# A change to a kernel

A Trainium2 kernel in raw Bass for eight cores. Each change is traced through the code before it is run; then its result is given, and at the end why.

## The inputs

From the reference program:

~~~python
kernel_name = 'mk_seq_postln_d1_jaxref_2048_823dc1'
def setup_inputs(seed: int = 0):
    np.random.seed(seed)
    _w = jnp.asarray
    def _L0_attn_setup():
        import jax, jax.numpy as jnp
        import numpy as np
        import math
        B, T, DIM, NH = (2, 2048, 2048, 16)
        HD = DIM // NH
        def rotate_half(x):
            h = x.shape[-1] // 2
            return jnp.concatenate([-x[..., h:], x[..., :h]], axis=-1)
        def rope_tables(t_len, rot_dim, base=10000.0, dtype=jnp.float32):
            inv_freq = 1.0 / base ** (jnp.arange(0, rot_dim, 2, dtype=dtype) / rot_dim)
            t = jnp.arange(t_len, dtype=dtype)
            ang = jnp.einsum('i,j->ij', t, inv_freq)
            return (jnp.sin(ang), jnp.cos(ang))
        def apply_rope(q, k, sin, cos):
            h = q.shape[-1] // 2
            q1, q2 = (q[..., :h], q[..., h:])
            k1, k2 = (k[..., :h], k[..., h:])
            sin = sin[None, None]
            cos = cos[None, None]
            q1r = q1 * cos + rotate_half(q1) * sin
            k1r = k1 * cos + rotate_half(k1) * sin
            return (jnp.concatenate([q1r, q2], axis=-1), jnp.concatenate([k1r, k2], axis=-1))
        key = jax.random.key(seed)
        ks = jax.random.split(key, 5)
        s = 1.0 / math.sqrt(DIM)
        return {'x': jax.random.normal(ks[0], (B, T, DIM), jnp.float32), 'wq': jax.random.normal(ks[1], (DIM, DIM), jnp.float32) * s, 'wk': jax.random.normal(ks[2], (DIM, DIM), jnp.float32) * s, 'wv': jax.random.normal(ks[3], (DIM, DIM), jnp.float32) * s, 'wo': jax.random.normal(ks[4], (DIM, DIM), jnp.float32) * s}
    _L0_attn_in = _L0_attn_setup()
    def _L0_ffn_setup():
        import jax, jax.numpy as jnp
        import numpy as np
        DIM = 2048
        HID = 5632
        ZERO_POINT = 128.0
        def _qlinear(x, wq, scale):
            W = (wq.astype(jnp.float32) - ZERO_POINT) * scale[:, None]
            return jnp.einsum('bsd,hd->bsh', x, W)
        key = jax.random.key(seed)
        ks = jax.random.split(key, 7)
        B, S = (4, 2048)
        sg = jax.random.uniform(ks[1], (HID,)) * (0.02 / np.sqrt(DIM)) + 0.0001
        su = jax.random.uniform(ks[3], (HID,)) * (0.02 / np.sqrt(DIM)) + 0.0001
        sd = jax.random.uniform(ks[5], (DIM,)) * (0.02 / np.sqrt(HID)) + 0.0001
        return {'x': jax.random.normal(ks[0], (B, S, DIM), dtype=jnp.float32), 'wq_gate': jax.random.randint(ks[2], (HID, DIM), 0, 256, dtype=jnp.int32), 's_gate': sg, 'wq_up': jax.random.randint(ks[4], (HID, DIM), 0, 256, dtype=jnp.int32), 's_up': su, 'wq_down': jax.random.randint(ks[6], (DIM, HID), 0, 256, dtype=jnp.int32), 's_down': sd}
    _L0_ffn_in = _L0_ffn_setup()
    _d = {
        "L0_attn_x": _L0_attn_in["x"],
        "L0_attn_wq": _L0_attn_in["wq"],
        "L0_attn_wk": _L0_attn_in["wk"],
        "L0_attn_wv": _L0_attn_in["wv"],
        "L0_attn_wo": _L0_attn_in["wo"],
        "L0_ffn_wq_gate": _L0_ffn_in["wq_gate"],
        "L0_ffn_s_gate": _L0_ffn_in["s_gate"],
        "L0_ffn_wq_up": _L0_ffn_in["wq_up"],
        "L0_ffn_s_up": _L0_ffn_in["s_up"],
        "L0_ffn_wq_down": _L0_ffn_in["wq_down"],
        "L0_ffn_s_down": _L0_ffn_in["s_down"],
    }
    _x0 = _d["L0_attn_x"]
    _d["L0_attn_x"] = jax.random.normal(jax.random.fold_in(jax.random.key(seed), 1), (8, 2048, 2048), dtype=_x0.dtype)
    del _x0
    return _d
~~~

## The kernel

This version passes the check below. Parts that the changes do not touch are left out, as marked.

~~~python
import math
import numpy as np
import ml_dtypes
import concourse.bass as bass
import concourse.mybir as mybir
from concourse.bass_utils import run_bass_kernel_spmd
F32 = mybir.dt.float32
BF16 = mybir.dt.bfloat16
I32 = mybir.dt.int32
AF = mybir.ActivationFunctionType
AL = mybir.AluOpType
bfdt = ml_dtypes.bfloat16
T = 2048
D = 2048
NH = 16
HD = 128
HID = 5632
NT = 16
NDI = 16
NHT = 44
NG = 11
NM = 4 * NH
NU = 8 * NM
C_SHIFT = 24.0
ASCL = 1.0 / math.sqrt(HD)
EPS = 1e-5
ARENA_F32_COLS = 53120
KB = 1024
OFF_XT = 0
OFF_WO = 64 * KB
OFF_QT = 96 * KB
OFF_KT = 104 * KB
OFF_V = 112 * KB
OFF_VTS = 120 * KB
OFF_W = 124 * KB
OFF_P = 144 * KB
OFF_COS = 160 * KB
OFF_GTB = 164 * KB
OFF_RT1 = 168 * KB
OFF_RT2 = 172 * KB
OFF_ACC = 176 * KB
OFF_ACCB = 184 * KB
OFF_LROW = 186 * KB
OFF_RB = 190 * KB
OFF_YST = 194 * KB
NW = 5
NP = 8
OFF_YTB = 0
OFF_WOB = 32 * KB
OFF_X1T = 96 * KB
OFF_GU = 128 * KB
OFF_X1O = (192 * KB, 152 * KB)
OFF_XRS = 160 * KB
OFF_ROU = 176 * KB
OFF_HT = 0
OFF_GS = 88 * KB
OFF_R = 88 * KB
OFF_WD = 152 * KB
OFF_SD = 168 * KB
OFF_RR = 176 * KB
OFF_XC = 192 * KB
OFF_C = 204 * KB
OFF_ONB = OFF_C
OFF_SG = OFF_C + 256
OFF_SU = OFF_C + 432
OFF_LQ = OFF_C + 624
OFF_RLQ = OFF_C + 656
OFF_BST = OFF_C + 704
OFF_MV = OFF_C + 896
OFF_SDV = OFF_C + 912
OFF_RS = OFF_C + 920
OFF_NM = OFF_C + 928
OFF_BS2 = OFF_C + 1024
OFF_MV2 = OFF_C + 2560
OFF_SD2 = OFF_C + 2688
OFF_RS2 = OFF_C + 2752
OFF_NM2 = OFF_C + 2816
def build_program():
    nc = bass.Bass("TRN2", target_bir_lowering=False)
    x_h = nc.dram_tensor("x", [T, D], F32, kind="ExternalInput").ap()
    xT_h = nc.dram_tensor("xT", [D, T], F32, kind="ExternalInput").ap()
    wq_h = nc.dram_tensor("wq_c", [NH, 128, D], F32, kind="ExternalInput").ap()
    wk_h = nc.dram_tensor("wk_c", [NH, 128, D], F32, kind="ExternalInput").ap()
    wv_h = nc.dram_tensor("wv_c", [NH, 128, D], F32, kind="ExternalInput").ap()
    wo_h = nc.dram_tensor("wo_T", [D, D], F32, kind="ExternalInput").ap()
    wg_h = nc.dram_tensor("wg_c", [NHT, 128, 2048], I32, kind="ExternalInput").ap()
    wu_h = nc.dram_tensor("wu_c", [NHT, 128, 2048], I32, kind="ExternalInput").ap()
    wd_h = nc.dram_tensor("wd_c", [4 * NG, 128, 2048], I32, kind="ExternalInput").ap()
    sg_h = nc.dram_tensor("sg_c", [128, NHT], F32, kind="ExternalInput").ap()
    su_h = nc.dram_tensor("su_c", [128, NHT], F32, kind="ExternalInput").ap()
    sd_h = nc.dram_tensor("sd_b", [128, 2048], F32, kind="ExternalInput").ap()
    out_h = nc.dram_tensor("out", [T, D], F32, kind="ExternalOutput").ap()
    y_sp = nc.dram_tensor("y_sp", [NH, 128, T], BF16, kind="Internal").ap()
    rl_sp = nc.dram_tensor("rl_sp", [NM, 512], F32, kind="Internal").ap()
    x1f = nc.dram_tensor("x1f", [T, D], F32, kind="Internal").ap()
    x1b = nc.dram_tensor("x1b", [T, D], BF16, kind="Internal").ap()
    r_sp = nc.dram_tensor("r_sp", [T // 2, D], F32, kind="Internal").ap()
# ... lines 98 to 105 left out
    AB = nc.alloc_sbuf_tensor("AB", [128, ARENA_F32_COLS], F32)
    PS = nc.alloc_psum_tensor("PS", [128, 4096], F32)
    ps_ap = PS.ap()
    def f32(off_b, p, cols):
        return AB.ap()[0:p, off_b // 4: off_b // 4 + cols]
    def bf16(off_b, p, cols):
        return AB.ap()[0:p, off_b // 4: off_b // 4 + cols // 2].bitcast(BF16)
    def bank(b, n=1):
        return ps_ap[:, b * 512:(b + n) * 512]
    XT = bf16(OFF_XT, 128, NDI * 2048)
    QT = [bf16(OFF_QT + i * 4096, 128, 2048) for i in range(2)]
    KT = [bf16(OFF_KT + i * 4096, 128, 2048) for i in range(2)]
    V = [bf16(OFF_V + i * 4096, 128, 2048) for i in range(2)]
    VTS = bf16(OFF_VTS, 128, 2048)
    W = [bf16(OFF_W + i * 4096, 128, 2048) for i in range(NW)]
    P = [bf16(OFF_P + i * 2048, 128, 1024) for i in range(NP)]
    COS = bf16(OFF_COS, 64, 2048)
    GTB = bf16(OFF_GTB, 64, 2048)
    RT1 = bf16(OFF_RT1, 64, 2048)
    RT2 = bf16(OFF_RT2, 64, 2048)
    ACC = [f32(OFF_ACC + i * 4096, 128, 1024) for i in range(2)]
    ACCB = [bf16(OFF_ACCB + i * 1024, 128, 512) for i in range(2)]
    LROW = [f32(OFF_LROW + i * 2048, 1, 512) for i in range(2)]
    LQ = [f32(OFF_LQ + i * 16, 128, 4) for i in range(2)]
    RLQ = [f32(OFF_RLQ + i * 16, 128, 4) for i in range(2)]
    RB = [f32(OFF_RB + i * 2048, 128, 512) for i in range(2)]
    YST = [bf16(OFF_YST + i * 1024, 128, 512) for i in range(3)]
    ONB = bf16(OFF_ONB, 128, 128)
    YTB = [bf16(OFF_YTB + i * 16 * KB, 128, NH * 512) for i in range(2)]
    WO = [bf16(OFF_WO + y * 4096 if y < 8 else OFF_WOB + (y - 8) * 4096, 128, 2048) for y in range(NH)]
    X1T = bf16(OFF_X1T, 128, NDI * 1024)
    XRS = [f32(OFF_XRS + i * 8192, 128, 2048) for i in range(2)]
    ROU = [f32(OFF_ROU + i * 8192, 128, 2048) for i in range(2)]
    X1O = [f32(OFF_X1O[i], 128, 2048) for i in range(2)]
    BST = [f32(OFF_BST + i * 96, 128, 24) for i in range(2)]
    MV = [f32(OFF_MV + i * 8, 128, 2) for i in range(2)]
    SDV = [f32(OFF_SDV + i * 4, 128, 1) for i in range(2)]
    RS = [f32(OFF_RS + i * 4, 128, 1) for i in range(2)]
    NMR = [f32(OFF_NM + i * 4, 128, 1) for i in range(2)]
    HT = bf16(OFF_HT, 128, NHT * 1024)
    GW = [bf16(OFF_GU + i * 8192, 128, 2048) for i in range(3)]
    UW = [bf16(OFF_GU + i * 8192 + 4096, 128, 2048) for i in range(3)]
    GS = [f32(OFF_GS + i * 4096, 128, 1024) for i in range(2)]
    WD = [bf16(OFF_WD + i * 4096, 128, 2048) for i in range(4)]
    SDB = f32(OFF_SD, 128, 2048)
    RR = [f32(OFF_RR + i * 2048, 128, 512) for i in range(8)]
    T2 = [f32(OFF_RR + i * 8192, 128, 2048) for i in range(2)]
    XC = [f32(OFF_XC + i * 2048, 128, 512) for i in range(4)]
    R = [f32(OFF_R + i * 8192, 128, 2048) for i in range(8)]
    SGC = f32(OFF_SG, 128, NHT)
    SUC = f32(OFF_SU, 128, NHT)
    BS2 = [f32(OFF_BS2 + i * 768, 128, 192) for i in range(2)]
    MV2 = [f32(OFF_MV2 + i * 64, 128, 16) for i in range(2)]
    SD2 = [f32(OFF_SD2 + i * 32, 128, 8) for i in range(2)]
    RS2 = [f32(OFF_RS2 + i * 32, 128, 8) for i in range(2)]
    NM2 = [f32(OFF_NM2 + i * 32, 128, 8) for i in range(2)]
    def sem(name):
        return nc.alloc_semaphore(name)
    c_tab = sem("c_tab")
    xt_ld = [sem(f"xt_ld{i}") for i in range(NDI)]
    w_ld = [sem(f"w_ld{i}") for i in range(NW)]
    wo_ld = [sem(f"wo_ld{i}") for i in range(NH)]
    pe_pro = sem("pe_pro"); pe_job = sem("pe_job"); pe_s = sem("pe_s"); pe_pv = sem("pe_pv"); pe_l = sem("pe_l")
    act_pro = sem("act_pro"); act_job = sem("act_job"); act_exp = sem("act_exp"); act_l = sem("act_l")
    dve_k0 = sem("dve_k0"); dve_rp = sem("dve_rp"); dve_rope = sem("dve_rope")
    dve_acc = sem("dve_acc"); dve_r = sem("dve_r"); dve_y = sem("dve_y")
    vt_ld = [sem(f"vt_ld{i}") for i in range(4)]
    lq_ld = [sem(f"lq_ld{i}") for i in range(2)]
    rl_st = [sem(f"rl_st{i}") for i in range(2)]
    rb_ld = [sem(f"rb_ld{i}") for i in range(2)]
    y_st = [sem(f"y_st{i}") for i in range(3)]
    yt_ld = [sem(f"yt_ld{i}") for i in range(2)]
    x_ld = [sem(f"x_ld{i}") for i in range(2)]
    x1f_st = [sem(f"x1f_st{i}") for i in range(2)]
    x1b_st = [sem(f"x1b_st{i}") for i in range(2)]
    x1t_ld = [sem(f"x1t_ld{i}") for i in range(NDI)]
    pe_o = sem("pe_o")
    dve_ra = sem("dve_ra"); dve_st = sem("dve_st"); dve_ag = sem("dve_ag"); dve_rs = sem("dve_rs"); dve_nm = sem("dve_nm")
    act_sq = sem("act_sq"); act_no = sem("act_no")
    gu_ld = [sem(f"gu_ld{i}") for i in range(3)]
    wd_ld = [sem(f"wd_ld{i}") for i in range(4)]
    sd_ld = sem("sd_ld")
    xc_ld = [sem(f"xc_ld{i}") for i in range(4)]
    r_st = [sem(f"r_st{i}") for i in range(8)]
    t2_ld = [sem(f"t2_ld{i}") for i in range(2)]
    out_st = [sem(f"out_st{i}") for i in range(4)]
    pe_gu = sem("pe_gu"); pe_wd = sem("pe_wd"); pe_dn = sem("pe_dn")
    act_sil = sem("act_sil"); act_sq2 = sem("act_sq2"); act_n2 = sem("act_n2")
    dve_dq = sem("dve_dq"); dve_ht = sem("dve_ht"); dve_wq = sem("dve_wq"); dve_de = sem("dve_de"); dve_ad = sem("dve_ad")
    dve_s2 = sem("dve_s2"); dve_ag2 = sem("dve_ag2"); dve_r2 = sem("dve_r2"); dve_m2 = sem("dve_m2"); dve_n2 = sem("dve_n2")
    def job_at(s):
        return 4 + 12 * (s // 32) + (6 * (s % 32)) // 16
    def jobs_done_in(s):
        h, r = divmod(s, 32)
        if h >= NH - 1:
            return []
        return [j for j in range(12) if 6 * r <= 16 * j + 15 < 6 * r + 6]
    def l_bank(m):
        s = 8 * m + 9
        return 7 - job_at(s) % 2 if s < 32 * (NH - 1) else 6 + m % 2
    def y_stored(m, i):
        return 16 * len([q for q in range(m + 1) if q % 3 == i])
    with nc.Block() as blk:
        @blk.sync
        def _(s_):
            s_.dma_start(out=COS, in_=cos_h.ap()).then_inc(c_tab, 16)
            s_.dma_start(out=GTB, in_=g_h.ap()).then_inc(c_tab, 16)
            s_.dma_start(out=ONB, in_=ones_h.ap()).then_inc(c_tab, 16)
            s_.dma_start(out=SGC, in_=sg_h).then_inc(c_tab, 16)
            s_.dma_start(out=SUC, in_=su_h).then_inc(c_tab, 16)
            def v_transpose(hh, c):
                s_.dma_start_transpose(
                    V[hh % 2][:, c * 512:(c + 1) * 512].rearrange("p (b t) -> p b t", b=4),
                    VTS[:, c * 512:(c + 1) * 512]).then_inc(vt_ld[c], 16)
            s_.wait_ge(act_pro, 1)
            for c in range(4):
                v_transpose(0, c)
            for s in range(NU + 9):
                h, r = divmod(s, 32)
                k = s % 8
                if h < NH - 1 and r in (24, 27, 30):
                    c = (r - 24) // 3
                    s_.wait_ge(act_job, 4 + 12 * h + 8 + c + 1)
                    if h >= 1:
                        s_.wait_ge(pe_pv, 32 * h)
                    v_transpose(h + 1, c)
                if 1 <= h < NH and r == 0:
                    s_.wait_ge(act_job, 4 + 12 * h)
                    v_transpose(h, 3)
                if k == 2 and s >= 10:
                    m = (s - 10) // 8
                    s_.wait_ge(act_l, m + 1)
                    if m >= 2:
                        s_.wait_ge(dve_r, m - 1)
                    s_.dma_start(out=LQ[m % 2], in_=LROW[m % 2]).then_inc(lq_ld[m % 2], 16)
                if k == 5 and s >= 13:
                    m = (s - 13) // 8
                    s_.wait_ge(dve_r, m + 1)
                    s_.dma_start(out=rl_sp[m].rearrange("(p j) -> p j", j=4),
                                 in_=RLQ[m % 2]).then_inc(rl_st[m % 2], 16)
                if k == 6 and s >= 14:
                    m = (s - 14) // 8
                    s_.wait_ge(rl_st[m % 2], 16 * (m // 2 + 1))
                    if m >= 2:
                        s_.wait_ge(dve_y, m - 1)
                    s_.dma_start(out=RB[m % 2],
                                 in_=rl_sp[m:m + 1, :].to_broadcast([128, 512])).then_inc(rb_ld[m % 2], 16)
                if k == 0 and s >= 16:
                    m = (s - 16) // 8
                    s_.wait_ge(dve_y, m + 1)
                    s_.dma_start(out=y_sp[m // 4][:, (m % 4) * 512:(m % 4 + 1) * 512],
                                 in_=YST[m % 3]).then_inc(y_st[m % 3], 16)
                if s in (8 * 60 + 17, 8 * 61 + 17):
                    cq = (s - 497) // 8
                    s_.wait_ge(pe_job, 184)
                    for i in range(3):
                        s_.wait_ge(y_st[i], y_stored(60 + cq, i))
                    s_.dma_start(out=YTB[cq].rearrange("p (h t) -> p h t", h=NH),
                                 in_=y_sp[:, :, cq * 512:(cq + 1) * 512].rearrange("h p t -> p h t")
                                 ).then_inc(yt_ld[cq], 16)
                if s == 508:
                    s_.wait_ge(dve_rope, 5 + 2 * (NH - 1))
                    for tt in range(2):
                        s_.dma_start(out=XRS[tt], in_=x_h[tt * 128:(tt + 1) * 128, :]).then_inc(x_ld[tt], 16)
# ... lines 270 to 297 left out
            def xc_load(n):
                th, q = divmod(n, 32)
                dc, tt = divmod(q, 8)
                tg = th * 8 + tt
                s_.dma_start(out=XC[n % 4], in_=x1f[tg * 128:(tg + 1) * 128, dc * 512:(dc + 1) * 512]
                             ).then_inc(xc_ld[n % 4], 16)
# ... lines 304 to 361 left out
            def gu_load(i):
                g.dma_start(out=GW[i % 3], in_=wg_h[i % NHT]).then_inc(gu_ld[i % 3], 16)
                g.dma_start(out=UW[i % 3], in_=wu_h[i % NHT]).then_inc(gu_ld[i % 3], 16)
# ... lines 365 to 390 left out
        def _(t):
            t.wait_ge(w_ld[0], 16)
            t.wait_ge(w_ld[1], 16)
            for di in range(NDI):
                t.wait_ge(xt_ld[di], 16)
                for wi in range(2):
                    for c in range(4):
                        mm = t.matmul(bank(4 * wi + c)[:, 0:512], W[wi][:, di * 128:(di + 1) * 128],
                                      XT[:, di * 2048 + c * 512:di * 2048 + (c + 1) * 512],
                                      start=(di == 0), stop=(di == NDI - 1))
                    if di == NDI - 1:
                        mm.then_inc(pe_pro, 1)
            def job_matmul(G, wi, c, di):
                mm = t.matmul(bank(6 + G % 2)[:, 0:512], W[wi % NW][:, di * 128:(di + 1) * 128],
                              XT[:, di * 2048 + c * 512:di * 2048 + (c + 1) * 512],
                              start=(di == 0), stop=(di == NDI - 1))
                if di == NDI - 1:
                    mm.then_inc(pe_job, 1)
            t.wait_ge(w_ld[2], 16)
            t.wait_ge(dve_k0, 1)
            for G in range(4):
                if G >= 2:
                    t.wait_ge(act_job, G - 1)
                for di in range(NDI):
                    job_matmul(G, 2, G, di)
            def scores(u):
                h, m, k = u // 32, u // 8, u % 8
                if u < 2:
                    t.wait_ge(act_pro, 1)
                else:
                    t.wait_ge(act_exp, u - 1)
                if h == 0 and k == 0:
                    t.wait_ge(dve_rope, 2 + m)
                elif u % 32 == 0:
                    t.wait_ge(dve_rope, 5 + 2 * h)
                for kk in range(2):
                    mm = t.matmul(bank(2 * (u % 2) + kk)[:, 0:512],
                                  KT[h % 2][:, (2 * k + kk) * 128:(2 * k + kk + 1) * 128],
                                  QT[h % 2][:, (m % 4) * 512:(m % 4 + 1) * 512], start=True, stop=True)
                mm.then_inc(pe_s, 1)
            def key_sums(m):
                t.wait_ge(dve_acc, 8 * (m + 1))
                s = 8 * m + 9
                t.wait_ge(act_job, job_at(s) if s < 32 * (NH - 1) else 184)
                if m >= 1:
                    t.wait_ge(act_l, m)
                t.matmul(bank(l_bank(m))[:, 0:512], ONB, ACCB[m % 2], start=True, stop=True).then_inc(pe_l, 1)
            scores(0)
            for s in range(NU):
                h, r = divmod(s, 32)
                m, k = divmod(s, 8)
                if s + 1 < NU:
                    scores(s + 1)
                if k == 1 and m >= 1:
                    key_sums(m - 1)
                if h < NH - 1:
                    for f in range(6 * r, 6 * r + 6):
                        j, di = divmod(f, 16)
                        G = 4 + 12 * h + j
                        wi = 3 * (h + 1) + j // 4
                        if di == 0:
                            if j % 4 == 0:
                                t.wait_ge(w_ld[wi % NW], 16 * (wi // NW + 1))
                            t.wait_ge(act_job, G - 1)
                            if s >= 10:
                                t.wait_ge(act_l, (s - 2) // 8)
                        job_matmul(G, wi, j % 4, di)
                t.wait_ge(act_exp, s + 1)
                if k == 0:
                    if m >= 2:
                        t.wait_ge(dve_y, m - 1)
                    else:
                        t.wait_ge(dve_k0, 2)
                if m % 4 == 0 and k % 2 == 0:
                    t.wait_ge(vt_ld[k // 2], 16 * (h + 1))
                for kk in range(2):
                    mm = t.matmul(bank(4 + m % 2)[:, 0:512],
                                  V[h % 2][:, (2 * k + kk) * 128:(2 * k + kk + 1) * 128],
                                  P[s % NP][:, kk * 512:(kk + 1) * 512],
                                  start=(k == 0 and kk == 0), stop=(k == 7 and kk == 1))
                mm.then_inc(pe_pv, 1)
            key_sums(NM - 1)
            for tt in range(NT):
                if tt == 0:
                    t.wait_ge(act_exp, NU)
                elif tt == 1:
                    t.wait_ge(dve_y, NM)
                    t.wait_ge(act_l, NM)
                else:
                    t.wait_ge(dve_ra, tt - 1)
                cq = tt // 4
                if tt % 4 == 0:
                    t.wait_ge(yt_ld[cq % 2], 16 * (cq // 2 + 1))
                for y in range(NH):
                    if tt == 0:
                        t.wait_ge(wo_ld[y], 16)
                    for c in range(4):
                        mm = t.matmul(bank((tt % 2) * 4 + c)[:, 0:512],
                                      YTB[cq % 2][:, y * 512 + (tt % 4) * 128:y * 512 + (tt % 4 + 1) * 128],
                                      WO[y][:, c * 512:(c + 1) * 512],
                                      start=(y == 0), stop=(y == NH - 1))
                mm.then_inc(pe_o, 1)
            for th in range(2):
                for ht in range(NHT):
                    i = th * NHT + ht
                    par = i % 2
                    t.wait_ge(dve_dq, i + 1)
                    if i < 2:
                        t.wait_ge(dve_ra, 15 + i)
                    elif ht < 2:
# ... lines 501 to 503 left out
                    for di in range(NDI):
                        if ht == 0:
                            t.wait_ge(x1t_ld[di], 16 * (th + 1))
                        for c in range(2):
                            mm = t.matmul(bank(par * 4 + c)[:, 0:512], GW[i % 3][:, di * 128:(di + 1) * 128],
                                          X1T[:, di * 1024 + c * 512:di * 1024 + (c + 1) * 512],
                                          start=(di == 0), stop=(di == NDI - 1))
                    mm.then_inc(pe_gu, 1)
                    for di in range(NDI):
                        for c in range(2):
                            mm = t.matmul(bank(par * 4 + 2 + c)[:, 0:512], UW[i % 3][:, di * 128:(di + 1) * 128],
                                          X1T[:, di * 1024 + c * 512:di * 1024 + (c + 1) * 512],
                                          start=(di == 0), stop=(di == NDI - 1))
                    mm.then_inc(pe_gu, 1)
                def down(p, h2, tt):
                    gi = p * NG + h2 // 4
                    return t.matmul(bank(tt)[:, 0:512], HT[:, h2 * 1024 + tt * 128:h2 * 1024 + (tt + 1) * 128],
                                    WD[gi % 4][:, (h2 % 4) * 512:(h2 % 4 + 1) * 512],
                                    start=(h2 == 0), stop=(h2 == NHT - 1))
                for dc in range(4):
# ... lines 524 to 526 left out
                    for tt in range(8):
# ... lines 528 to 531 left out
                        for h2 in range(4):
                            mm = down(p, h2, tt)
                    mm.then_inc(pe_wd, 1)
                    for gq in range(1, g_tail):
                        t.wait_ge(dve_wq, p * NG + gq + 1)
                        for h2 in range(4 * gq, 4 * gq + 4):
                            for tt in range(8):
                                mm = down(p, h2, tt)
                        mm.then_inc(pe_wd, 1)
                    t.wait_ge(dve_wq, p * NG + NG)
                    for tt in range(8):
                        for h2 in range(4 * g_tail, NHT):
                            mm = down(p, h2, tt)
                        mm.then_inc(pe_dn, 1)
        @blk.scalar
        def _(sc):
            sc.wait_ge(pe_pro, 1)
            sc.copy(VTS, bank(0, 4)[:, 0:2048]).then_inc(act_pro, 1)
            for G in range(4):
                sc.wait_ge(pe_job, G + 1)
                sc.copy(QT[0][:, G * 512:(G + 1) * 512], bank(6 + G % 2)[:, 0:512]).then_inc(act_job, 1)
            def expo(u):
                sc.wait_ge(pe_s, u + 1)
                if u >= NP:
                    mo, ko = divmod(u - NP, 8)
                    sc.wait_ge(pe_pv, u - NP + 1)
                    sc.wait_ge(dve_acc, 8 * mo + max(ko, 1))
                sc.activation(P[u % NP], bank(2 * (u % 2), 2)[:, 0:1024], AF.Exp,
                              bias=-C_SHIFT, scale=ASCL).then_inc(act_exp, 1)
            def sums_row(m):
                sc.wait_ge(pe_l, m + 1)
                if m >= 2:
                    sc.wait_ge(lq_ld[m % 2], 16 * (m // 2))
                sc.copy(LROW[m % 2], bank(l_bank(m))[0:1, 0:512]).then_inc(act_l, 1)
            expo(0)
            for s in range(NU):
                h = s // 32
                if s + 1 < NU:
                    expo(s + 1)
                for j in jobs_done_in(s):
                    G = 4 + 12 * h + j
                    c = j % 4
                    sc.wait_ge(pe_job, G + 1)
                    if j < 4:
                        dst = QT[(h + 1) % 2][:, c * 512:(c + 1) * 512]
                    elif j < 8:
                        dst = KT[(h + 1) % 2][:, c * 512:(c + 1) * 512]
                    else:
                        sc.wait_ge(vt_ld[c], 16 * (h + 1))
                        dst = VTS[:, c * 512:(c + 1) * 512]
                    sc.copy(dst, bank(6 + G % 2)[:, 0:512]).then_inc(act_job, 1)
                if s % 8 == 1 and s >= 9:
                    sums_row((s - 9) // 8)
            sums_row(NM - 1)
            for tt in range(NT):
                q = tt % 2
                sc.wait_ge(dve_ag, tt + 1)
                sc.activation(SDV[q], MV[q][:, 1:2], AF.Sqrt, bias=EPS, scale=1.0).then_inc(act_sq, 1)
                sc.wait_ge(dve_nm, tt + 1)
                if tt == 0:
                    for i in range(3):
                        sc.wait_ge(y_st[i], y_stored(NM - 1, i))
                if tt >= 2:
                    sc.wait_ge(x1f_st[q], 16 * (tt // 2))
                    sc.wait_ge(x1b_st[q], 16 * (tt // 2))
                sc.activation(X1O[q], ROU[q], AF.Identity, bias=NMR[q], scale=RS[q]).then_inc(act_no, 1)
            for th in range(2):
                for ht in range(NHT):
                    i = th * NHT + ht
                    sc.wait_ge(pe_gu, 2 * i + 1)
                    if i >= 2:
                        sc.wait_ge(dve_ht, i - 1)
                    sc.activation(GS[i % 2], bank((i % 2) * 4, 2)[:, 0:1024], AF.Silu,
                                  bias=0.0, scale=SGC[:, ht:ht + 1]).then_inc(act_sil, 1)
                    if th == 1 and ht == 2:
                        sc.wait_ge(dve_ag2, 8)
                        sc.activation(SD2[0], MV2[0][:, 1:16:2], AF.Sqrt, bias=EPS, scale=1.0).then_inc(act_sq2, 1)
# ... lines 609 to 616 left out
        def _(v):
            v.wait_ge(pe_pro, 2)
            v.tensor_copy(KT[0][:, 1024:2048], bank(6, 2)[:, 0:1024]).then_inc(dve_k0, 1)
            v.tensor_copy(KT[0][:, 0:1024], bank(4, 2)[:, 0:1024]).then_inc(dve_k0, 1)
            v.wait_ge(c_tab, 16 * 5)
            v.wait_ge(dve_k0, 2)
            n_rp = [0]
            n_rope = [0]
            def rope_part(x, c0, n, part):
                if part == 0:
                    if n_rope[0]:
                        v.wait_ge(dve_rope, n_rope[0])
                    v.tensor_tensor(RT1[:, 0:n], x[0:64, c0:c0 + n], COS[:, c0:c0 + n], AL.mult).then_inc(dve_rp, 1)
                elif part == 1:
                    v.tensor_tensor(RT2[0:32, 0:n], x[32:64, c0:c0 + n], GTB[32:64, c0:c0 + n],
                                    AL.mult).then_inc(dve_rp, 1)
                elif part == 2:
                    v.tensor_tensor(RT2[32:64, 0:n], x[0:32, c0:c0 + n], GTB[0:32, c0:c0 + n],
                                    AL.mult).then_inc(dve_rp, 1)
                    n_rp[0] += 3
                else:
                    v.wait_ge(dve_rp, n_rp[0])
                    v.tensor_tensor(x[0:64, c0:c0 + n], RT1[:, 0:n], RT2[:, 0:n], AL.add).then_inc(dve_rope, 1)
                    n_rope[0] += 1
            for part in range(4):
                rope_part(KT[0], 0, 2048, part)
            for c in range(4):
                v.wait_ge(act_job, c + 1)
                for part in range(4):
                    rope_part(QT[0], c * 512, 512, part)
            def recip(m):
                v.wait_ge(lq_ld[m % 2], 16 * (m // 2 + 1))
                if m >= 2:
                    v.wait_ge(rl_st[m % 2], 16 * (m // 2))
                v.reciprocal(RLQ[m % 2], LQ[m % 2]).then_inc(dve_r, 1)
            def y_scale(m):
                v.wait_ge(pe_pv, 8 * (m + 1))
                v.wait_ge(rb_ld[m % 2], 16 * (m // 2 + 1))
                if m >= 3:
                    v.wait_ge(y_st[m % 3], 16 * (m // 3))
                v.tensor_tensor(YST[m % 3], bank(4 + m % 2)[:, 0:512], RB[m % 2], AL.mult).then_inc(dve_y, 1)
            for s in range(NU):
                h, r = divmod(s, 32)
                m, k = divmod(s, 8)
                if k == 1:
                    v.wait_ge(act_exp, s + 1)
                    v.tensor_tensor(ACC[m % 2], P[(s - 1) % NP], P[s % NP], AL.add).then_inc(dve_acc, 1)
                elif k >= 2:
                    v.wait_ge(act_exp, s + 1)
                    v.wait_ge(dve_acc, 8 * m + k - 1)
                    v.tensor_tensor(ACC[m % 2], ACC[m % 2], P[s % NP], AL.add).then_inc(dve_acc, 1)
                if k == 7:
                    v.wait_ge(dve_acc, 8 * m + 7)
                    if m >= 2:
                        v.wait_ge(pe_l, m - 1)
                    v.tensor_tensor(ACCB[m % 2], ACC[m % 2][:, 0:512], ACC[m % 2][:, 512:1024],
                                    AL.add).then_inc(dve_acc, 1)
                if h < NH - 1:
                    if r == 12:
                        v.wait_ge(act_job, 4 + 12 * h + 4)
                    if 12 <= r < 16:
                        rope_part(QT[(h + 1) % 2], 0, 2048, r - 12)
                    if r == 23:
                        v.wait_ge(act_job, 4 + 12 * h + 8)
                    if 23 <= r < 27:
                        rope_part(KT[(h + 1) % 2], 0, 2048, r - 23)
                if k == 4 and s >= 12:
                    recip((s - 12) // 8)
                if k == 7 and s >= 15:
                    y_scale((s - 15) // 8)
            recip(NM - 1)
            y_scale(NM - 1)
            def gu_dequant(i):
                v.wait_ge(gu_ld[i % 3], 32 * (i // 3 + 1))
                v.tensor_scalar(GW[i % 3], GW[i % 3], -128.0, None, AL.add)
                v.tensor_scalar(UW[i % 3], UW[i % 3], -128.0, None, AL.add).then_inc(dve_dq, 1)
            def wd_dequant(gi):
                v.wait_ge(wd_ld[gi % 4], 16 * (gi // 4 + 1))
                v.tensor_scalar(WD[gi % 4], WD[gi % 4], -128.0, None, AL.add).then_inc(dve_wq, 1)
            for tt in range(NT):
                q = tt % 2
                v.wait_ge(pe_o, tt + 1)
                v.wait_ge(x_ld[q], 16 * (tt // 2 + 1))
                if tt >= 2:
                    v.wait_ge(act_no, tt - 1)
                v.tensor_tensor(ROU[q], bank(q * 4, 4)[:, 0:2048], XRS[q], AL.add).then_inc(dve_ra, 1)
                v.wait_ge(dve_ra, tt + 1)
                for c in range(4):
                    v.bn_stats(BST[q][:, 6 * c:6 * c + 6], ROU[q][:, c * 512:(c + 1) * 512]).then_inc(dve_st, 1)
                v.wait_ge(dve_st, 4 * (tt + 1))
                v.bn_aggr(MV[q], BST[q]).then_inc(dve_ag, 1)
                v.wait_ge(act_sq, tt + 1)
                v.reciprocal(RS[q], SDV[q]).then_inc(dve_rs, 1)
                v.wait_ge(dve_rs, tt + 1)
                v.scalar_tensor_tensor(NMR[q], MV[q][:, 0:1], -1.0, RS[q], AL.mult, AL.mult).then_inc(dve_nm, 1)
                if tt == 13:
                    gu_dequant(0)
                    gu_dequant(1)
            for th in range(2):
                for ht in range(NHT):
                    i = th * NHT + ht
                    v.wait_ge(act_sil, i + 1)
                    v.wait_ge(pe_gu, 2 * i + 2)
                    v.scalar_tensor_tensor(HT[:, ht * 1024:(ht + 1) * 1024], bank((i % 2) * 4 + 2, 2)[:, 0:1024],
                                           SUC[:, ht:ht + 1], GS[i % 2], AL.mult, AL.mult).then_inc(dve_ht, 1)
                    if ht + 2 < NHT:
                        gu_dequant(i + 2)
                    if th == 1 and ht == 3:
                        v.wait_ge(act_sq2, 1)
                        v.reciprocal(RS2[0], SD2[0]).then_inc(dve_r2, 1)
                        v.wait_ge(dve_r2, 1)
                        v.scalar_tensor_tensor(NM2[0], MV2[0][:, 0:16:2], -1.0, RS2[0], AL.mult, AL.mult
                                               ).then_inc(dve_m2, 1)
                        v.wait_ge(dve_m2, 1)
                    if th == 1 and 5 <= ht < 21 and ht % 2 == 1:
                        t8 = (ht - 5) // 2
                        v.wait_ge(t2_ld[t8 % 2], 16 * (t8 // 2 + 1))
                        v.tensor_scalar(T2[t8 % 2], T2[t8 % 2], RS2[0][:, t8:t8 + 1], NM2[0][:, t8:t8 + 1],
                                        AL.mult, AL.add).then_inc(dve_n2, 1)
                    if ht == 40:
                        for gi in range(th * 4 * NG, th * 4 * NG + 3):
                            wd_dequant(gi)
                def residual(p, tt):
                    return RR[tt] if p < 4 else R[tt][:, (p % 4) * 512:(p % 4 + 1) * 512]
                def evict(p, tt):
                    n = 8 * p + tt
                    v.wait_ge(pe_dn, n + 1)
                    if 1 <= p < 4:
                        v.wait_ge(r_st[tt], 16 * p)
                    v.tensor_tensor(residual(p, tt), bank(tt)[:, 0:512],
                                    SDB[:, (p % 4) * 512:(p % 4 + 1) * 512], AL.mult).then_inc(dve_de, 1)
                def add_stats(p, tt):
                    n = 8 * p + tt
                    v.wait_ge(xc_ld[n % 4], 16 * (n // 4 + 1))
                    v.wait_ge(dve_de, n + 1)
                    v.tensor_tensor(residual(p, tt), residual(p, tt), XC[n % 4], AL.add).then_inc(dve_ad, 1)
                    v.wait_ge(dve_ad, n + 1)
                    o = tt * 24 + (p % 4) * 6
                    v.bn_stats(BS2[p // 4][:, o:o + 6], residual(p, tt)).then_inc(dve_s2, 1)
                def aggregate(p, tt):
                    v.wait_ge(dve_s2, 8 * p + tt + 1)
                    v.bn_aggr(MV2[p // 4][:, 2 * tt:2 * tt + 2], BS2[p // 4][:, tt * 24:tt * 24 + 24]
                              ).then_inc(dve_ag2, 1)
                if th == 0:
                    v.wait_ge(sd_ld, 16)
                for dc in range(4):
                    p = th * 4 + dc
                    for gq in range(NG):
                        if gq == 10 and p < 7:
                            for tt in range(8):
                                evict(p, tt)
                        if p * NG + gq + 3 < (th + 1) * 4 * NG:
                            wd_dequant(p * NG + gq + 3)
                        if dc >= 1 and gq < 2:
                            for tt in range(4 * gq, 4 * gq + 4):
                                add_stats(p - 1, tt)
# ... lines 773 to 778 left out
            def finish_tile(tt):
                v.wait_ge(act_sq2, 1 + tt + 1)
                v.reciprocal(RS2[1][:, tt:tt + 1], SD2[1][:, tt:tt + 1]).then_inc(dve_r2, 1)
                v.wait_ge(dve_r2, 1 + tt + 1)
                v.scalar_tensor_tensor(NM2[1][:, tt:tt + 1], MV2[1][:, 2 * tt:2 * tt + 1], -1.0,
                                       RS2[1][:, tt:tt + 1], AL.mult, AL.mult).then_inc(dve_m2, 1)
                v.wait_ge(dve_m2, 1 + tt + 1)
                v.tensor_scalar(R[tt][:, 0:1024], R[tt][:, 0:1024], RS2[1][:, tt:tt + 1], NM2[1][:, tt:tt + 1],
                                AL.mult, AL.add).then_inc(dve_n2, 1)
            for tt in range(8):
                evict(7, tt)
# ... lines 790 to 793 left out
def _host_prep(inputs):
# ... lines 795 to 805 left out
    def wblk(w, n):
        return np.ascontiguousarray(
            w.T.reshape(NDI, 128, n, 128).transpose(2, 1, 0, 3).reshape(n, 128, D))
    shared = {
# ... lines 810 to 816 left out
        "sd_b": np.ascontiguousarray(np.tile(sd.reshape(1, 2048), (128, 1))),
# ... lines 818 to 825 left out
def kernel(**inputs):
    in_maps = _host_prep(inputs)
    nc = build_program()
    res = run_bass_kernel_spmd(nc, in_maps, core_ids=list(range(8)))
    return np.stack([r["out"] for r in res.results])
~~~

## The check

Each version is built for the chip and then run in the instruction-level simulator with its race detector on. The run must end, and the outputs must be finite and agree with the reference within bounds. A version can fail by a data race, a semaphore race, a deadlock, NaN or inf, wrong values, a read of memory that it has not written, or a refusal by the build. The simulator fills memory that was never written with NaN and refuses most reads of bytes that still belong to an earlier tile.

## Change 1, to the kernel above

~~~diff
--- before.py
+++ after.py
@@ -40,9 +40,9 @@
 OFF_RT2 = 172 * KB
 OFF_ACC = 176 * KB
 OFF_ACCB = 184 * KB
-OFF_LROW = 186 * KB
-OFF_RB = 190 * KB
-OFF_YST = 194 * KB
+OFF_RB = 186 * KB
+OFF_YST = 190 * KB
+OFF_YU = 193 * KB
 NW = 5
 NP = 8
 OFF_YTB = 0
@@ -63,7 +63,6 @@
 OFF_ONB = OFF_C
 OFF_SG = OFF_C + 256
 OFF_SU = OFF_C + 432
-OFF_LQ = OFF_C + 624
 OFF_RLQ = OFF_C + 656
 OFF_BST = OFF_C + 704
 OFF_MV = OFF_C + 896
@@ -125,10 +124,9 @@
     RT2 = bf16(OFF_RT2, 64, 2048)
     ACC = [f32(OFF_ACC + i * 4096, 128, 1024) for i in range(2)]
     ACCB = [bf16(OFF_ACCB + i * 1024, 128, 512) for i in range(2)]
-    LROW = [f32(OFF_LROW + i * 2048, 1, 512) for i in range(2)]
-    LQ = [f32(OFF_LQ + i * 16, 128, 4) for i in range(2)]
     RLQ = [f32(OFF_RLQ + i * 16, 128, 4) for i in range(2)]
     RB = [f32(OFF_RB + i * 2048, 128, 512) for i in range(2)]
+    YU = [f32(OFF_YU + i * 2048, 128, 512) for i in range(3)]
     YST = [bf16(OFF_YST + i * 1024, 128, 512) for i in range(3)]
     ONB = bf16(OFF_ONB, 128, 128)
     YTB = [bf16(OFF_YTB + i * 16 * KB, 128, NH * 512) for i in range(2)]
@@ -166,11 +164,10 @@
     w_ld = [sem(f"w_ld{i}") for i in range(NW)]
     wo_ld = [sem(f"wo_ld{i}") for i in range(NH)]
     pe_pro = sem("pe_pro"); pe_job = sem("pe_job"); pe_s = sem("pe_s"); pe_pv = sem("pe_pv"); pe_l = sem("pe_l")
-    act_pro = sem("act_pro"); act_job = sem("act_job"); act_exp = sem("act_exp"); act_l = sem("act_l")
+    act_pro = sem("act_pro"); act_job = sem("act_job"); act_exp = sem("act_exp"); act_y = sem("act_y")
     dve_k0 = sem("dve_k0"); dve_rp = sem("dve_rp"); dve_rope = sem("dve_rope")
     dve_acc = sem("dve_acc"); dve_r = sem("dve_r"); dve_y = sem("dve_y")
     vt_ld = [sem(f"vt_ld{i}") for i in range(4)]
-    lq_ld = [sem(f"lq_ld{i}") for i in range(2)]
     rl_st = [sem(f"rl_st{i}") for i in range(2)]
     rb_ld = [sem(f"rb_ld{i}") for i in range(2)]
     y_st = [sem(f"y_st{i}") for i in range(3)]
@@ -234,17 +231,11 @@
                     v_transpose(h, 3)
                 if k == 2 and s >= 10:
                     m = (s - 10) // 8
-                    s_.wait_ge(act_l, m + 1)
-                    if m >= 2:
-                        s_.wait_ge(dve_r, m - 1)
-                    s_.dma_start(out=LQ[m % 2], in_=LROW[m % 2]).then_inc(lq_ld[m % 2], 16)
-                if k == 5 and s >= 13:
-                    m = (s - 13) // 8
                     s_.wait_ge(dve_r, m + 1)
                     s_.dma_start(out=rl_sp[m].rearrange("(p j) -> p j", j=4),
                                  in_=RLQ[m % 2]).then_inc(rl_st[m % 2], 16)
-                if k == 6 and s >= 14:
-                    m = (s - 14) // 8
+                if k == 4 and s >= 12:
+                    m = (s - 12) // 8
                     s_.wait_ge(rl_st[m % 2], 16 * (m // 2 + 1))
                     if m >= 2:
                         s_.wait_ge(dve_y, m - 1)
@@ -433,8 +424,11 @@
                 s = 8 * m + 9
                 t.wait_ge(act_job, job_at(s) if s < 32 * (NH - 1) else 184)
                 if m >= 1:
-                    t.wait_ge(act_l, m)
-                t.matmul(bank(l_bank(m))[:, 0:512], ONB, ACCB[m % 2], start=True, stop=True).then_inc(pe_l, 1)
+                    t.wait_ge(dve_r, m)
+                for j in range(4):
+                    mm = t.matmul(bank(l_bank(m))[:, j:j + 1], ACCB[m % 2].rearrange("p (q j) -> p j q", j=4)[:, j, :],
+                                  ONB[:, 0:1], start=True, stop=True)
+                mm.then_inc(pe_l, 1)
             scores(0)
             for s in range(NU):
                 h, r = divmod(s, 32)
@@ -453,12 +447,12 @@
                                 t.wait_ge(w_ld[wi % NW], 16 * (wi // NW + 1))
                             t.wait_ge(act_job, G - 1)
                             if s >= 10:
-                                t.wait_ge(act_l, (s - 2) // 8)
+                                t.wait_ge(dve_r, (s - 2) // 8)
                         job_matmul(G, wi, j % 4, di)
                 t.wait_ge(act_exp, s + 1)
                 if k == 0:
                     if m >= 2:
-                        t.wait_ge(dve_y, m - 1)
+                        t.wait_ge(act_y, m - 1)
                     else:
                         t.wait_ge(dve_k0, 2)
                 if m % 4 == 0 and k % 2 == 0:
@@ -474,8 +468,8 @@
                 if tt == 0:
                     t.wait_ge(act_exp, NU)
                 elif tt == 1:
-                    t.wait_ge(dve_y, NM)
-                    t.wait_ge(act_l, NM)
+                    t.wait_ge(act_y, NM)
+                    t.wait_ge(dve_r, NM)
                 else:
                     t.wait_ge(dve_ra, tt - 1)
                 cq = tt // 4
@@ -558,11 +552,11 @@
                     sc.wait_ge(dve_acc, 8 * mo + max(ko, 1))
                 sc.activation(P[u % NP], bank(2 * (u % 2), 2)[:, 0:1024], AF.Exp,
                               bias=-C_SHIFT, scale=ASCL).then_inc(act_exp, 1)
-            def sums_row(m):
-                sc.wait_ge(pe_l, m + 1)
-                if m >= 2:
-                    sc.wait_ge(lq_ld[m % 2], 16 * (m // 2))
-                sc.copy(LROW[m % 2], bank(l_bank(m))[0:1, 0:512]).then_inc(act_l, 1)
+            def product_off(m):
+                sc.wait_ge(pe_pv, 8 * (m + 1))
+                if m >= 3:
+                    sc.wait_ge(dve_y, m - 2)
+                sc.copy(YU[m % 3], bank(4 + m % 2)[:, 0:512]).then_inc(act_y, 1)
             expo(0)
             for s in range(NU):
                 h = s // 32
@@ -580,9 +574,9 @@
                         sc.wait_ge(vt_ld[c], 16 * (h + 1))
                         dst = VTS[:, c * 512:(c + 1) * 512]
                     sc.copy(dst, bank(6 + G % 2)[:, 0:512]).then_inc(act_job, 1)
-                if s % 8 == 1 and s >= 9:
-                    sums_row((s - 9) // 8)
-            sums_row(NM - 1)
+                if s % 8 == 0 and s >= 8:
+                    product_off(s // 8 - 1)
+            product_off(NM - 1)
             for tt in range(NT):
                 q = tt % 2
                 sc.wait_ge(dve_ag, tt + 1)
@@ -645,16 +639,16 @@
                 for part in range(4):
                     rope_part(QT[0], c * 512, 512, part)
             def recip(m):
-                v.wait_ge(lq_ld[m % 2], 16 * (m // 2 + 1))
+                v.wait_ge(pe_l, m + 1)
                 if m >= 2:
                     v.wait_ge(rl_st[m % 2], 16 * (m // 2))
-                v.reciprocal(RLQ[m % 2], LQ[m % 2]).then_inc(dve_r, 1)
+                v.reciprocal(RLQ[m % 2], bank(l_bank(m))[:, 0:4]).then_inc(dve_r, 1)
             def y_scale(m):
-                v.wait_ge(pe_pv, 8 * (m + 1))
+                v.wait_ge(act_y, m + 1)
                 v.wait_ge(rb_ld[m % 2], 16 * (m // 2 + 1))
                 if m >= 3:
                     v.wait_ge(y_st[m % 3], 16 * (m // 3))
-                v.tensor_tensor(YST[m % 3], bank(4 + m % 2)[:, 0:512], RB[m % 2], AL.mult).then_inc(dve_y, 1)
+                v.tensor_tensor(YST[m % 3], YU[m % 3], RB[m % 2], AL.mult).then_inc(dve_y, 1)
             for s in range(NU):
                 h, r = divmod(s, 32)
                 m, k = divmod(s, 8)
@@ -680,8 +674,8 @@
                         v.wait_ge(act_job, 4 + 12 * h + 8)
                     if 23 <= r < 27:
                         rope_part(KT[(h + 1) % 2], 0, 2048, r - 23)
-                if k == 4 and s >= 12:
-                    recip((s - 12) // 8)
+                if k == 1 and s >= 9:
+                    recip((s - 9) // 8)
                 if k == 7 and s >= 15:
                     y_scale((s - 15) // 8)
             recip(NM - 1)
~~~

### Trace

1. The hunks, in order.
 - Offsets: RB moves to 186 KB, YST to 190 KB; new YU at 193 KB (3 × 2048 B, to 199 KB). LROW and LQ go.
 - Semaphores: `act_l` and `lq_ld` go, `act_y` comes.
 - Sync queue: the LQ load goes; the RLQ store moves to k == 2, the RB load to k == 4.
 - `key_sums`: four one-column matmuls with ACCB stationary into columns 0..3 of `l_bank(m)`.
 - PE waits: `act_l` becomes `dve_r`; the wait guarding banks 4/5 becomes `act_y`.
 - ACT: `sums_row` becomes `product_off`, copying bank 4+m%2 to YU[m%3].
 - DVE: `recip` reads PSUM and moves to k == 1; `y_scale` reads YU.

2. Are the new key sums right and legal? `ACCB[m % 2].rearrange("p (q j) -> p j q", j=4)[:, j, :]` is [128, 128] with column step 4, and partitions stay in dim 0. The product with `ONB[:, 0:1]` puts the sum for query 4q+j at partition q, column j. `rl_sp[m].rearrange("(p j) -> p j", j=4)` stores RLQ[q, j] at element 4q+j, which matches. Four starts in one bank each clear written-bits; by the Trainium skill's PSUM page a start clears bits, not data, and each column is one complete overwrite, so nothing is lost. DVE reads one PSUM input, in fp32. Closed.

3. Can a projection job overwrite `l_bank(m)` before DVE reads it? `key_sums(m)` runs at s = 8m+9, in the bank opposite to the current job. A new job has di == 0 only when f is a multiple of 16. At r = 1, 9, 17, 25, f spans 6..11, 54..59, 102..107, 150..155, with no multiple of 16. From s = 10 a new job waits `dve_r` ≥ (s-2)//8, which is 1 at s = 10 and 2 at s = 18. The bank has been read by then. In the last head, banks 6+m%2 alternate and `dve_r` ≥ m covers them; tt == 1 waits `dve_r` ≥ 64 before using banks 4..7.

4. Is there a cycle? At s = 9 DVE waits `pe_l` ≥ 1; PE needs `dve_acc` ≥ 8, made by DVE at s = 7, and job copies by ACT for jobs already finished. DVE's own wait `act_exp` ≥ 10 depends on scores(9), issued before key_sums(0). At a middle trip, m = 30, recip runs at s = 249 and needs `rl_st[0]` ≥ 240, from the store of m = 28 issued at s = 234. The RB load is at s = 252, y_scale at 255, the store at 256. Last: RLQ store at 514, RB at 516, Y store at 520, all inside `range(NU + 9)`. ACT `product_off(m)` at s = 8(m+1) needs PV of stage s-1 and `dve_y` ≥ m-2 from y_scale(m-3), at stage 8m-9. PE at s = 8m needs `act_y` ≥ m-1, made at ACT stage 8(m-1). No cycle appears.

5. Slot reuse. YU[m%3] is rewritten only after `dve_y` ≥ m-2, i.e. after y_scale(m-3) read it. ACT copies bank 4+m%2 after `pe_pv` ≥ 8(m+1), and PV of m+2 waits for `act_y` ≥ m+1. RLQ waits for the store of m-2; RB waits for `dve_y` ≥ m-1. ACCB waits for `pe_l` ≥ m-1. These hold.

6. What later buffers lie on the moved bytes? X1O[0] is 192..200 KB and covers YST[2] (192..193) and all of YU. ACT at tt == 0 waits every `y_st[i]` for `y_stored(NM - 1, i)` before writing it. Each store followed `dve_y`, so the YU reads are over too. This one is guarded.

7. ROU[1] is `OFF_ROU + 8192`, 184..192 KB. Before, it lay over ACCB, LROW and RB[0]; YST was at 194..197 KB, under X1O[0]. Now it lies over ACCB, both RB slots (186..190), YST[0] (190..191) and YST[1] (191..192). RB is read by DVE itself in y_scale, after its load was awaited, with DVE's own wait on `dve_ra` ≥ 1 in tile 0 between; the new matter is YST, read by store DMAs.

8. Which stores may still be reading? The last uses are m = 61 in YST[1], m = 62 in YST[2], m = 63 in YST[0]. ROU[1] is first written at tt = 1 by `v.tensor_tensor(ROU[q], bank(q * 4, 4)[:, 0:2048], XRS[q], AL.add)` after `pe_o` ≥ 2 and `x_ld[1]` ≥ 16; the `act_no` wait begins at tt == 2.
 For m = 61: at s = 505 the sync queue waits `y_stored(61, i)` before issuing more, and `x_ld[1]` is issued at s = 508. So `x_ld[1]` orders that store.
 For m = 63: its store is issued at s = 520, after the x loads, with its own completion on `y_st[0]`. `x_ld[1]` says nothing about it.

9. Does `pe_o` ≥ 2 carry it? PE tt = 0 waits `act_exp` ≥ 512, `yt_ld[0]` (needing only m ≤ 60) and `wo_ld`; tt = 1 waits `act_y` ≥ 64 and `dve_r` ≥ 64. None includes `y_st[0]` for m = 63. PE does not even wait for `dve_y` 64 any longer, though DVE queue order still puts y_scale(63) earlier.
 Does DVE get it through ACT? In tt = 0 DVE waits `act_sq` ≥ 1, which ACT raises before its y_st waits. The next `act_sq` wait, ≥ 2, comes after the ROU[1] write. The wo loads' queue code is left out, and no printed line ties `wo_ld` to the Y stores.

10. So the DMA reading YST[0] for m = 63 (bytes 190..191 KB) and DVE's write of ROU[1] at tt = 1 have no edge between them. In time the store is likely to finish first, since 128 output matmuls run meanwhile, so values may well be right; but the accesses are unordered. The guard on ACT protects X1O, where YST used to live, and did not move with it.

11. Weighing: key sums, bank handover, slots and queues hold. The one fault is the relocated YST[0] under ROU[1], unordered on every schedule. With the race detector on, a data race is the expected first failure. The uncertainty left is whether the unseen wo-load lines contain an ordering wait.

Verdict before the run: it fails with a data race (chance of passing: 10 in 100).

### Result

The version failed with a data race.

~~~text
RaceCondition: Single-core race (core 0)
WRITE(AB) without proper synchronization with prior op READ(AB) that updates y_st0 to 352, but this WRITE only waited on y_st0 >= 336. The prior op is SDMA packets on HWDGE queue of SP (qSPDynamicHW) engines 0,1,2,3,4,5,6,7,8,9,10,11,12,13,14,15 (#264 on engine 0).
Prior Instruction I-676 :  SP DMACopy out=[dt.bfloat16@y_sp_set+3933696:[[2048, 128], [1, 512]]] in=[dt.bfloat16@AB_set+97280:[[106240, 128], [1, 512]]] queue=qSPDynamicHW mode=Copy oob_is_err=True cce_op=AluOpType.bypass single_packet=False ant_dge_precooked=True  update:S[y_st0]+=16
Current Instruction I-23860 : DVE TensorTensor out=[dt.float32@AB_set+47104:[[53120, 128], [1, 2048]]] in=[dt.float32@PS_set+2048:[[4096, 128], [1, 2048]], dt.float32@AB_set+43008:[[53120, 128], [1, 2048]]] op=AluOpType.add  update:S[dve_ra]++1
~~~

## Trying a fix

Steps 8 to 10 found it: I-23860 is the ROU[1] write at tt == 1, I-676 the store of m = 63 from YST[0], raising `y_st0` to 352. The 336 comes from y_scale(63). DVE needs its own wait for the stores before that write.

~~~diff
--- before.py
+++ after.py
@@ -692,4 +692,7 @@
                 v.wait_ge(pe_o, tt + 1)
                 v.wait_ge(x_ld[q], 16 * (tt // 2 + 1))
+                if tt == 1:
+                    for i in range(2):
+                        v.wait_ge(y_st[i], y_stored(NM - 1, i))
                 if tt >= 2:
                     v.wait_ge(act_no, tt - 1)
~~~

The wait asks for 352 on `y_st[0]` and 336 on `y_st[1]`, the final counts, so both YST slots under ROU[1] are read out first. y_scale(63) stands earlier in the DVE queue, so the store at s = 520 does not depend on this wait and no cycle appears. YST[2] and YU stay guarded by ACT. The left-out queue lines and a race hidden behind this one are the remaining risk; both look small. Chance of passing: 90 in 100.

The patched version passed the check.

The pass confirms that the store of m = 63 was the missing edge; the patched version was not run on a chip. The patch cures the fault. It gives up any overlap of that store with tile 1's add; the `y_st[1]` wait repeats an order that `x_ld[1]` already gave. "DVE needs its own wait" is too strong: ACT's `y_st` waits, moved above the `act_sq` activation at tt == 0, would serve too.

## Why change 1 failed

The rule, from the code and the message, is that the write must be ordered after the store's completion, and the store's full count shows that. In the passing kernel YST lay at 194 to 197 KB, under X1O[0], so ACT's waits at tt == 0 protected it. The Trainium skill's DMA page says that only the full increment shows completion, so a chip could store overwritten Y values too; that was not run.

The trace in hindsight. The forecast of the first run was right, and for the right cause; steps 7 to 10 decided it. One supporting claim is weaker than it sounds. Step 10 says "128 output matmuls run meanwhile". The count is right (2 × 64), and PE order puts them after `key_sums(63)`, on which the store also depends, but nothing places them after that store. Tile 0 waits for `act_exp`, `yt_ld[0]` and `wo_ld`, and tile 1 for `act_y` and `dve_r`; no printed line puts any of these behind `y_scale(63)`, so the time margin was a guess. Steps 9 and 11 left open the unseen wo-load lines. The message settles that, since the best wait it credits to the write on that semaphore is the one in `y_scale(63)`. The patched version's pass fits: the printed lines of the slots, the key sums and the bank handover were left as they were.

To carry over. When a change moves a buffer that a DMA still reads, find every later buffer on its new bytes and check that the write to that buffer is ordered after the last DMA's read, for instance by its full count. A wait that guarded the old bytes on another engine does not follow the move.
